# A change to a kernel

A Trainium2 kernel in Tile for eight cores. Each change is traced through the code before it is run; then its result is given, and at the end why.

## The kernel

This version passes the check below.

~~~python
import contextlib
import concourse.bass as bass
import concourse.tile as tile
from concourse import mybir
from concourse.masks import make_identity
DT = mybir.dt
AF = mybir.ActivationFunctionType
ALU = mybir.AluOpType
AX = mybir.AxisListType
ET = mybir.EngineType
BF, F16, F32, F32R, I32 = DT.bfloat16, DT.float16, DT.float32, DT.float32r, DT.int32
NB, NQ, NK, D, L = 4, 100, 1444, 128, 64
NH, HD = 16, 8
E, F = 8, 352
SHIFT = 8.0
SCALE = HD ** -0.5
CORES = ("core_a", "core_b", "hbm")
KMAP = {}
for _s in range(6):
    for _p in range(2):
        KMAP[2 * _s + _p] = (_s if _p == 0 else 4 + _s) if _s < 4 else (8 + (_s - 4) if _p == 0 else 10 + (_s - 4))
def input_shard_spec():
    return {"x": (CORES, None, None), "ctx_512": (CORES, None, None)}
def kernel(tc, ins, outs):
    nc = tc.nc
    out = outs[0]
    x, ctx = ins["x"], ins["ctx_512"]
    V, G, A, T = nc.vector, nc.gpsimd, nc.scalar, nc.tensor
    with (
        tc.sbuf_pool(name="const", bufs=1) as cp,
        tc.sbuf_pool(name="work", bufs=2) as wp,
        tc.sbuf_pool(name="pbuf", bufs=4) as pb,
        tc.tile_pool(name="dram", bufs=1, space=bass.MemoryType.DRAM) as dp,
        contextlib.ExitStack() as stack,
        tc.manual_schedule(engines={ET.PE, ET.Activation, ET.DVE, ET.Pool, ET.SP}),
    ):
        pools = {}
        turn = [0]
        def ring(dtype=F32):
            turn[0] += 1
            return pools["m"].tile([128, 2, 512 if dtype == F32 else 1024], dtype, name="sc", tag=f"sc{turn[0] % 3}", bufs=1)
        def misc_tile(dtype=F32):
            return pools["m"].tile([128, 512 if dtype == F32 else 1024], dtype, name="misc", tag="misc", bufs=1)
        x_sb = cp.tile([NQ, NB, D], BF, name="x_sb")
        zz = cp.tile([128, NB, 12, L], BF, name="zz")
        wq_sb = cp.tile([128, D], BF, name="wq_sb")
        wk_sb = cp.tile([128, 2, L], BF, name="wk_sb")
        wo_sb = cp.tile([128, D], BF, name="wo_sb")
        wg_sb = cp.tile([24, D], BF, name="wg_sb")
        w1T = cp.tile([128, 2, E * F], BF, name="w1T")
        w2_sb = cp.tile([128, E, F], BF, name="w2_sb")
        g2 = cp.tile([128, 2], BF, name="g2")
        wrm = cp.tile([128, 512], BF, name="wrm")
        V.memset(wrm[:], 0.0)
        G.memset(zz[:, :, 11, :], 0.0)
        nc.sync.dma_start(out=x_sb[:, 0, :], in_=x[0, :, :])
        nc.sync.dma_start(out=zz[:, 0, 0:11, :], in_=ctx[0, 0:1408, :].rearrange("(p c) l -> p c l", p=128))
        nc.sync.dma_start(out=wk_sb[:], in_=ins["L0_xattn_Wkv"][:, :].rearrange("(a p) l -> p a l", a=2))
        nc.sync.dma_start(out=wq_sb[:], in_=ins["L0_xattn_Wq"][:, :])
        for par in range(2):
            nc.sync.dma_start(out=zz[64 * par : 64 * par + 36, par::2, 11, :], in_=ctx[par::2, 1408:1444, :].rearrange("b p l -> p b l"))
        nc.sync.dma_start(out=x_sb[:, 1:4, :], in_=x[1:4, :, :].rearrange("b t d -> t b d"))
        nc.sync.dma_start(out=zz[:, 1:4, 0:11, :], in_=ctx[1:4, 0:1408, :].rearrange("b (p c) l -> p b c l", p=128))
        nc.sync.dma_start(out=wo_sb[:], in_=ins["L0_xattn_Wo"][:, :])
        nc.sync.dma_start(out=wg_sb[:], in_=ins["L0_ffn_wqkv"][:, :])
        nc.sync.dma_start(out=g2[:, 0:1], in_=ins["g_xattn"][:].partition_broadcast(128))
        nc.sync.dma_start(out=g2[:, 1:2], in_=ins["g_ffn"][:].partition_broadcast(128))
        nc.sync.dma_start(out=w2_sb[:], in_=ins["L0_ffn_w2"][:, :, :].rearrange("e h f -> h e f"))
        w1d = dp.tile([2, E * F, D], BF, name="w1d")
        for a in range(2):
            nc.sync.dma_start(out=w1d[a].rearrange("(e f) h -> e f h", e=E), in_=ins["L0_ffn_w1"][:, a * F : (a + 1) * F, :])
        for a in range(2):
            nc.sync.dma_start_transpose(w1T[:, a : a + 1, :], w1d[a])
        idf = cp.tile([128, 128], F32, name="idf")
        idb = cp.tile([128, 128], BF, name="idb")
        hmask = cp.tile([128, 4], F32, name="hmask")
        nshift = cp.tile([128, 1], F32, name="nshift")
        nhalf = cp.tile([128, 4], F32, name="nhalf")
        tri = cp.tile([128, 8, 8], F32, name="tri")
        th = cp.tile([128, 2], F32, name="th")
        V.memset(nshift[:], 1.0)
        A.activation(th[:, 0:1], nshift[:], AF.Sqrt)
        make_identity(nc, idf[:])
        V.tensor_copy(idb[:], idf[:])
        V.tensor_reduce(hmask[:], idf[:].rearrange("p (g j d) -> p j g d", g=4, j=4), axis=AX.XY, op=ALU.add)
        V.memset(nhalf[:], -0.5)
        st = cp.tile([NQ, NB, 6], F32, name="st")
        mv = cp.tile([NQ, NB, 2], F32, name="mv")
        ve = cp.tile([NQ, NB], F32, name="ve")
        rs = cp.tile([NQ, NB], F32, name="rs")
        xn = cp.tile([NQ, NB, D], F32, name="xn")
        def rsqrt(dst, v, var, w):
            G.tensor_scalar(v, var, 1e-5, None, op0=ALU.add)
            G.tensor_tensor(dst, v, nhalf[0:NQ, 0:w], op=ALU.pow)
        def ln1_stats(b0, b1):
            for b in range(b0, b1):
                V.bn_stats(st[:, b, :], x_sb[:, b, :])
            for b in range(b0, b1):
                V.bn_aggr(mv[:, b, :], st[:, b, :])
            if b0 == 0:
                A.activation(ve[:, 0:1], mv[:, 0, 1:2], AF.Sqrt, bias=1e-5)
                A.activation(th[:, 0:1], nshift[:], AF.Exp)
                V.reciprocal(rs[:, 0:1], ve[:, 0:1])
            else:
                rsqrt(rs[:, b0:b1], ve[:, b0:b1], mv[:, b0:b1, 1], b1 - b0)
        def ln1_norm(b0, b1):
            for b in range(b0, b1):
                V.tensor_scalar(xn[:, b, :], x_sb[:, b, :], mv[:, b, 0:1], rs[:, b : b + 1], op0=ALU.subtract, op1=ALU.mult)
        def ln1(b0, b1):
            ln1_stats(b0, b1)
            ln1_norm(b0, b1)
        wqT = cp.tile([128, 128], F32, name="wqT")
        woT = cp.tile([128, 128], F32, name="woT")
        wgT = cp.tile([128, 24], F32, name="wgT")
        wkT = cp.tile([128, 128], BF, name="wkT")
        wvT = cp.tile([128, 128], BF, name="wvT")
        kt = [cp.tile([128, 12, 128], F32R, name=f"kt{b}") for b in range(NB)]
        zt = [cp.tile([128, 6, 128], BF, name=f"zt{b}") for b in range(NB)]
        vp = [cp.tile([128, 2, 6, 4, 40], F16, name=f"vp{b}") for b in range(NB)]
        for b in range(NB):
            G.memset(vp[b][:, :, :, :, 16:24], 1.0)
        xnT = cp.tile([128, NB * NQ], F32, name="xnT")
        qm = cp.tile([128, NB, 4, NQ], F32R, name="qm")
        H = (slice(0, 64), slice(64, 128))
        def zt_mm(b, m, s0=0, s1=6):
            for s in range(s0, s1):
                T.transpose(m[:, s * 128 : (s + 1) * 128], zz[:, b, 2 * s : 2 * s + 2, :].rearrange("p a l -> p (a l)"), idb[:])
        def zt_cp(b, m, E2, s0=0, s1=6):
            E2(zt[b][:, s0:s1, :].rearrange("p s k -> p (s k)"), m[:, s0 * 128 : s1 * 128])
        def k_mm(b, s0, s1, banks, o=0):
            for par in range(2):
                T.matmul(banks[par][:, o : o + 128 * (s1 - s0)], wkT[H[par], :], zt[b][H[par], s0:s1, :], start=True, stop=True)
        def v_mm(b, s0, s1, banks, o=0):
            for s in range(s0, s1):
                for par in range(2):
                    T.matmul(banks[par][:, o + 128 * (s - s0) : o + 128 * (s - s0 + 1)], zt[b][H[par], s, :], wvT[H[par], :], start=True, stop=True)
        def k_cp(b, s0, s1, src, E2, par=None):
            n = s1 - s0
            k0 = 0 if s0 == 0 else 8
            if par is None:
                E2(kt[b][:, k0 : k0 + 2 * n, :].rearrange("p (a c) k -> p a (c k)", a=2), src)
            else:
                E2(kt[b][:, k0 + par * n : k0 + (par + 1) * n, :].rearrange("p c k -> p (c k)"), src)
        def v_cp(b, s0, s1, src, E2):
            for lo, d in ((0, 0), (16, 24)):
                E2(
                    vp[b][:, :, s0:s1, :, d : d + 16].rearrange("p a s g m -> p a (s g) m"),
                    src.rearrange("p a (x m) -> p a x m", m=32)[:, :, :, lo : lo + 16],
                )
        def kv_mm(b, i):
            t = ring()
            bk = (t[:, 0, :], t[:, 1, :])
            if i == 1:
                k_mm(b, 0, 4, bk)
            elif i == 2:
                k_mm(b, 4, 6, bk)
                v_mm(b, 4, 6, bk, 256)
            else:
                v_mm(b, 0, 4, bk)
            return t
        def kv_cp(b, i, t):
            c = V.tensor_copy
            if i == 1:
                k_cp(b, 0, 4, t[:], c)
            elif i == 2:
                k_cp(b, 4, 6, t[:, :, 0:256], c)
                v_cp(b, 4, 6, t[:, :, 256:512], c)
            else:
                v_cp(b, 0, 4, t[:], c)
        def s_mm(b, c, h, ps=None):
            ps = ring() if ps is None else ps
            for gg in range(2):
                g = 2 * h + gg
                r = slice(32 * g, 32 * g + 32)
                if c < 11:
                    T.matmul(ps[:, gg, 0:400], kt[b][r, KMAP[c], :], qm[r, b, :, :].rearrange("p j q -> p (j q)"), start=True, stop=True)
                else:
                    for par in range(2):
                        T.matmul(ps[H[par], gg, 0:400], kt[b + par][r, KMAP[11], H[par]], qm[r, b + par, :, :].rearrange("p j q -> p (j q)"), start=True, stop=True)
            return ps
        def s_act(p, h, ps):
            A.activation(p[:, 2 * h : 2 * h + 2, :], ps[:, :, 0:400], AF.Exp, bias=-SHIFT, scale=SCALE)
        def av(os, b, c, p, first, last):
            r0, r1 = (0, 128) if c < 11 else (64 * (b % 2), 64 * (b % 2) + 36)
            for w, (lo, hi, c0) in enumerate(((300, 400, 8), (0, 300, 0))):
                for g in range(4):
                    T.matmul(os[32 * g : 32 * g + 32, lo:hi], vp[b][r0:r1, c % 2, c // 2, g, c0 : c0 + 32], p[r0:r1, g, lo:hi], start=first and w == 0, stop=last, skip_group_check=True)
        w2T = cp.tile([128, 22, 128], BF, name="w2T")
        def small_weights():
            A.activation(th[:], g2[:], AF.Tanh)
            mt = misc_tile(BF)
            T.transpose(mt[:, 0:128], wo_sb[:], idb[:])
            T.transpose(mt[:, 128:152], wg_sb[:], idb[0:24, 0:24])
            V.tensor_scalar(woT[:], mt[:, 0:128], th[:, 0:1], None, op0=ALU.mult)
            V.tensor_copy(wgT[:], mt[:, 128:152])
            G.memset(tri[:], 1.0)
            G.affine_select(out=tri[:], in_=tri[:], pattern=[[1, 8], [-1, 8]], compare_op=ALU.is_gt, fill=0.0, base=0, channel_multiplier=0)
            yield
        def w2_steps():
            for n0 in range(0, 22, 5):
                n1 = min(n0 + 5, 22)
                mt = misc_tile(BF)
                for c in range(n0, n1):
                    T.transpose(mt[:, 128 * (c - n0) : 128 * (c - n0) + 128], w2_sb[:].rearrange("p e f -> p (e f)")[:, c::22], idb[:])
                V.tensor_copy(w2T[:, n0:n1, :].rearrange("p c h -> p (c h)"), mt[:, 0 : (n1 - n0) * 128])
                yield
        x1s = cp.tile([NQ, NB, D], F32, name="x1s")
        xn2b = cp.tile([128, NB, NQ], BF, name="xn2b")
        gateB = cp.tile([128, NB, NQ], BF, name="gateB")
        gsc = cp.tile([NQ, NB], F32, name="gsc")
        res = [cp.tile([128, 2 if i == 0 else 1, D], BF, name=f"res{i}") for i in range(3)]
        for r in res:
            G.memset(r[96:128, :, :], 0.0)
        every = [cp.tile([128, 8, 2 if i == 0 else 1, D], BF, name=f"every{i}") for i in range(3)]
        RES = {0: (0, 0), 1: (0, 1), 2: (1, 0), 3: (2, 0)}
        late_act, now_act, ready3 = [], [], []
        def exp_tanh(dst, src, shape, name):
            t = wp.tile(shape, F32, name=name + "t")
            d = wp.tile(shape, F32, name=name + "d")
            A.activation(t[:], src, AF.Tanh, scale=0.5)
            V.tensor_scalar(d[:], t[:], -1.0, 1.0, op0=ALU.mult, op1=ALU.add)
            V.reciprocal(d[:], d[:])
            V.scalar_tensor_tensor(dst, t[:], 1.0, d[:], op0=ALU.add, op1=ALU.mult)
        late_act, now_act, ready3 = [], [], []
        def post(os, b, tail):
            ps = misc_tile
            osb = wp.tile([128, 400], F32, name="osb")
            V.tensor_copy(osb[:], os[:, 0:400])
            yield
            ot = ps()
            for j in range(4):
                T.transpose(ot[0:NQ, 128 * j : 128 * j + 128], osb[:, NQ * j : NQ * j + NQ], idf[:])
            otv = ot[0:NQ, :].rearrange("p (j g r) -> p j g r", j=4, g=4)
            r = wp.tile([NQ, 4, 4], F32, name="rcp")
            V.reciprocal(r[:, 0:3, :], otv[:, 0:3, :, 16])
            V.reciprocal(r[:, 3, :], otv[:, 3, :, 8])
            on = wp.tile([NQ, 4, 4, 8], F32, name="on")
            for j in range(4):
                o0 = (0, 8, 24, 24)[j]
                V.tensor_tensor(on[:, :, j, :], otv[:, j, :, o0 : o0 + 8], r[:, j, :].unsqueeze(2).to_broadcast([NQ, 4, 8]), op=ALU.mult)
            yield
            mt = ps()
            T.transpose(mt[:, 0:NQ], on[:].rearrange("p g j d -> p (g j d)"), idf[0:NQ, 0:NQ])
            onT = wp.tile([128, NQ], F32, name="onT")
            V.tensor_copy(onT[:], mt[:, 0:NQ])
            yield
            ma = ps()
            T.matmul(ma[0:NQ, 0:128], onT[:], woT[:], start=True, stop=True)
            x1 = x1s[:, b, :]
            V.tensor_tensor(x1, ma[0:NQ, 0:128], x_sb[:, b, :], op=ALU.add)
            st2 = wp.tile([NQ, 6], F32, name="st2")
            mv2 = wp.tile([NQ, 2], F32, name="mv2")
            rs2 = wp.tile([NQ, 1], F32, name="rs2")
            ve2 = wp.tile([NQ, 1], F32, name="ve2")
            V.bn_stats(st2[:], x1)
            V.bn_aggr(mv2[:], st2[:])
            rsqrt(rs2[:], ve2[:], mv2[:, 1:2], 1)
            yield
            xn2 = wp.tile([NQ, D], F32, name="xn2")
            V.tensor_scalar(xn2[:], x1, mv2[:, 0:1], rs2[:], op0=ALU.subtract, op1=ALU.mult)
            yield
            mx = ps()
            T.transpose(mx[:, 0:NQ], xn2[:], idf[0:NQ, 0:NQ])
            xn2T = wp.tile([128, NQ], F32, name="xn2T")
            V.tensor_copy(xn2T[:], mx[:, 0:NQ])
            if tail:
                V.tensor_copy(xn2b[:, b, :], mx[:, 0:NQ])
            else:
                G.tensor_copy(xn2b[:, b, :], xn2T[:])
            if tail:
                ready3.append(1)
            yield
            if not tail:
                yield
            mg = ps()
            T.matmul(mg[0:NQ, 0:24], xn2T[:], wgT[:], start=True, stop=True)
            qkv = wp.tile([NQ, 24], F32, name="qkv")
            V.tensor_copy(qkv[:], mg[0:NQ, 0:24])
            S3 = [NQ, 8, 8]
            pr = wp.tile(S3, F32, name="g_pr")
            mx8 = wp.tile([NQ, 8], F32, name="g_mx")
            V.tensor_tensor(pr[:], qkv[:, 0:8].unsqueeze(2).to_broadcast(S3), qkv[:, 8:16].unsqueeze(1).to_broadcast(S3), op=ALU.mult)
            V.tensor_reduce(mx8[:], pr[:], axis=AX.X, op=ALU.max)
            V.tensor_tensor(pr[:], pr[:], mx8[:].unsqueeze(2).to_broadcast(S3), op=ALU.subtract)
            ex = wp.tile([NQ, 2, 8, 8], F32, name="g_ex")
            if tail:
                yield
                exp_tanh(ex[:, 0, :, :], pr[:], S3, "g_ex")
                yield
            else:
                late_act.append(lambda: A.activation(ex[:, 0, :, :], pr[:], AF.Exp))
                yield
                yield
            nd = wp.tile([NQ, 2, 8], F32, name="g_nd")
            rd = wp.tile([NQ, 8], F32, name="g_rd")
            lg = wp.tile([NQ, 8], F32, name="g_lg")
            V.tensor_tensor(ex[:, 1, :, :], ex[:, 0, :, :], qkv[:, 16:24].unsqueeze(1).to_broadcast(S3), op=ALU.mult)
            V.tensor_reduce(nd[:], ex[:], axis=AX.X, op=ALU.add)
            V.reciprocal(rd[:], nd[:, 0, :])
            if tail:
                yield
            V.tensor_tensor(lg[:], nd[:, 1, :], rd[:], op=ALU.mult)
            m1 = wp.tile([NQ, 1], F32, name="g_m1")
            V.tensor_reduce(m1[:], lg[:], axis=AX.X, op=ALU.max, negate=True)
            el = wp.tile([NQ, 8], F32, name="g_el")
            if tail:
                lm = wp.tile([NQ, 8], F32, name="g_lm")
                V.tensor_scalar(lm[:], lg[:], m1[:], None, op0=ALU.add)
                yield
            else:
                late_act.append(lambda: A.activation(el[:], lg[:], AF.Exp, bias=m1[:]))
                yield
            gab = wp.tile([NQ, 8, 2, 8], F32, name="g_ab")
            num = wp.tile([NQ, 8], F32, name="g_num")
            other = lg[:].unsqueeze(1).to_broadcast(S3)
            own = lg[:].unsqueeze(2).to_broadcast(S3)
            V.tensor_tensor(gab[:, :, 1, :], other, own, op=ALU.is_equal)
            V.tensor_tensor(gab[:, :, 0, :], other, own, op=ALU.is_gt)
            V.tensor_tensor(gab[:, :, 1, :], gab[:, :, 1, :], tri[0:NQ], op=ALU.mult)
            V.tensor_reduce(num[:], gab[:], axis=AX.XY, op=ALU.add)
            if tail:
                yield
                exp_tanh(el[:], lm[:], [NQ, 8], "g_el")
            yield
            gr = wp.tile([NQ, 8, 16], F32, name="g_r")
            S16 = [NQ, 8, 16]
            V.scalar_tensor_tensor(gr[:], num[:].unsqueeze(2).to_broadcast(S16), 2.0, el[:].unsqueeze(2).to_broadcast(S16), op0=ALU.is_lt, op1=ALU.mult)
            yield
            mr = ps()
            T.transpose(mr[:, 0:NQ], gr[:].rearrange("p e i -> p (e i)"), idf[0:NQ, 0:NQ])
            V.tensor_copy(gateB[:, b, :], mr[:, 0:NQ])
            gs = wp.tile([NQ, 1], F32, name="g_s")
            V.tensor_reduce(gs[:], gr[:, :, 0], axis=AX.X, op=ALU.add)
            V.reciprocal(gs[:], gs[:])
            V.tensor_tensor(gsc[:, b : b + 1], gs[:], th[0:NQ, 1:2], op=ALU.mult)
            gated.add(b)
            todo, late[:] = late[:], []
            for a in todo:
                f_gate(*a)
            yield
        FC = [(0, 5), (5, 10), (10, 14), (14, 18), (18, 22)]
        hgs = {}
        def f_mm(b, k, warm=0):
            c0, c1 = FC[k]
            pf = ring()
            if warm:
                T.matmul(pf[:, 0, 0:warm], wrm[:, 0:128], wrm[:, 0:warm], start=True, stop=True)
            for a in range(2):
                for c in range(c0, c1):
                    T.matmul(pf[:, a, (c - c0) * NQ : (c - c0 + 1) * NQ], w1T[:, a, c::22], xn2b[:, b, :], start=True, stop=True)
            return pf
        def f_tanh(b, k, pf):
            n = (FC[k][1] - FC[k][0]) * NQ
            t = wp.tile([128, 5 * NQ], BF, name="f_t")
            A.activation(t[:, 0:n], pf[:, 0, 0:n], AF.Tanh, scale=0.5)
            return t
        def f_act(b, k, pf, t, tail=False):
            c0, c1 = FC[k]
            n = (c1 - c0) * NQ
            if k == 0:
                hgs[b] = wp.tile([128, 22, NQ], BF, name="hg", bufs=4)
            u = wp.tile([128, 5 * NQ], BF, name="f_u")
            h = hgs[b][:, c0:c1, :]
            if tail:
                gsb = wp.tile([128, 5 * NQ], BF, name="f_g")
                A.copy(gsb[:, 0:n], pf[:, 1, 0:n])
                gin = gsb[:, 0:n]
            else:
                gin = pf[:, 1, 0:n]
            V.scalar_tensor_tensor(u[:, 0:n], t[:, 0:n], 1.0, pf[:, 0, 0:n], op0=ALU.add, op1=ALU.mult)
            V.tensor_tensor(h.rearrange("p a q -> p (a q)"), u[:, 0:n], gin, op=ALU.mult)
        gated, late = set(), []
        def f_gate(b, k, E2):
            if b not in gated:
                late.append((b, k, E2))
                return
            c0, c1 = FC[k]
            E2.tensor_tensor(hgs[b][:, c0:c1, :], hgs[b][:, c0:c1, :], gateB[:, b, :].unsqueeze(1).to_broadcast([128, c1 - c0, NQ]), op=ALU.mult)
        def w2_mm(b, py, c0, c1):
            for c in range(c0, c1):
                T.matmul(py[0:NQ, 0:128], hgs[b][:, c, :], w2T[:, c, :], start=c == 0, stop=c == 21)
        def f_out(b, py):
            i, s = RES[b]
            V.scalar_tensor_tensor(res[i][0:NQ, s, :], py[0:NQ, 0:128], gsc[:, b : b + 1], x1s[:, b, :], op0=ALU.mult, op1=ALU.add)
        def f_second(b):
            py = misc_tile()
            w2_mm(b, py, 0, 22)
            f_out(b, py)
            yield
        def send(i):
            n = every[i].shape[2] * D
            ev = every[i][:].rearrange("p r b d -> p r (b d)")
            with tc.collective(replica_groups=[list(range(8))], shared_outs=[ev], sems=1) as cc:
                (recv,) = cc.sems
                inc = cc.remote_dma_broadcast_einops(ev, res[i][:].rearrange("p b d -> p (b d)"), remote_sem=recv, repeat="R p f -> S p R f")
                cc.wait_inc(recv, inc, acquire=[ev])
            b0, b1 = ((0, 2), (2, 3), (3, 4))[i]
            for b in range(b0, b1):
                o = out[:, :, :].rearrange("(r b) t d -> b t r d", b=NB)[b]
                for hf in range(2):
                    (nc.sync if hf else (A if i == 2 else nc.sync)).dma_start(out=o[:, 4 * hf : 4 * hf + 4, :], in_=every[i][0:NQ, 4 * hf : 4 * hf + 4, b - b0, :])
        pools["m"] = stack.enter_context(tc.psum_pool(name="ps", bufs=1))
        def spin(t, *ws):
            for w in ws:
                T.matmul(t[:, 0:w], wrm[:, 0:128], wrm[:, 0:w], start=False, stop=False, skip_group_check=True)
        turn[0] = 1
        s0 = ring()
        V.memset(s0[:, 0, :], 0.0)
        turn[0] = 0
        spin(s0[:, 0, :], *[512] * 6)
        tz = ring(BF)[:, 0, :]
        tw = pools["m"].tile([128, 1024], BF, name="os", bufs=1)
        ln1(0, 1)
        zt_mm(0, tz)
        zt_cp(0, tz, V.tensor_copy)
        for i in range(2):
            for par in range(2):
                T.transpose(tw[H[par], 128 * i : 128 * i + 128], wk_sb[:, i, :], idb[:])
        T.transpose(tw[:, 256:384], wq_sb[:], idb[:])
        spin(s0[:, 0, :], 256)
        tx = misc_tile()
        T.transpose(tx[:, 0:NQ], xn[:, 0, :], idf[0:NQ, 0:NQ])
        V.tensor_copy(wkT[:], tw[:, 0:128])
        A.copy(wqT[:], tw[:, 256:384])
        V.tensor_copy(xnT[:, 0:NQ], tx[:, 0:NQ])
        turn[0] = 2
        tk = ring()
        k_mm(0, 0, 4, (tk[:, 0, :], tk[:, 1, :]))
        tp = misc_tile()
        T.matmul(tp[:, 0:NQ], wqT[:], xnT[:, 0:NQ], start=True, stop=True)
        k_cp(0, 0, 4, tk[:, 0, :], A.copy, 0)
        V.tensor_tensor(qm[:, 0, :, :], tp[:, 0:NQ].unsqueeze(1).to_broadcast([128, 4, NQ]), hmask[:].unsqueeze(2).to_broadcast([128, 4, NQ]), op=ALU.mult)
        A.copy(wvT[:], tw[:, 128:256])
        k_cp(0, 0, 4, tk[:, 1, :], V.tensor_copy, 1)
        spin(s0[:, 0, :], 512, 512, 256)
        left = {}
        oss = {}
        def seq(*gens):
            for g in gens:
                yield from g
        def rest_q():
            ln1_stats(1, 4)
            yield
            yield from z_step(1)
            ln1_norm(1, 4)
            yield
            yield from z_step(2)
            mx = misc_tile()
            for b in range(1, NB):
                T.transpose(mx[:, (b - 1) * NQ : b * NQ], xn[:, b, :], idf[0:NQ, 0:NQ])
            V.tensor_copy(xnT[:, NQ : NB * NQ], mx[:, 0 : 3 * NQ])
            yield
            for b in range(1, NB):
                mq = misc_tile()
                T.matmul(mq[:, 0:NQ], wqT[:], xnT[:, b * NQ : (b + 1) * NQ], start=True, stop=True)
                V.tensor_tensor(qm[:, b, :, :], mq[:, 0:NQ].unsqueeze(1).to_broadcast([128, 4, NQ]), hmask[:].unsqueeze(2).to_broadcast([128, 4, NQ]), op=ALU.mult)
                yield
        def z_step(b):
            m = misc_tile(BF)
            zt_mm(b, m)
            zt_cp(b, m, V.tensor_copy)
            yield
        SS = [(b, c) for b in range(NB) for c in range(12 if b % 2 == 0 else 11)]
        XX = {0: ("K", 0, 3)}
        for n, u in zip([3, 5, 7, 9, 11, 13, 15, 17, 18, 20], [("K", 0, 2)] + [("K", b, i) for b, i in ((1, 1), (1, 3), (1, 2), (2, 1), (3, 1), (3, 2), (3, 3), (2, 3), (2, 2))]):
            XX[n] = u
        FN = []
        for n, u in zip(FN, [("F", b, i) for b in (0, 1, 2) for i in range(5)]):
            XX[n] = u
        N = len(SS)
        state = {}
        gens = [seq(rest_q(), small_weights(), z_step(3), w2_steps())]
        posts, fsec = [], []
        def pop(gens):
            while gens:
                try:
                    next(gens[0])
                    return True
                except StopIteration:
                    gens.pop(0)
            return False
        def pop_posts():
            live = False
            for g in list(posts):
                try:
                    next(g)
                    live = True
                except StopIteration:
                    posts.remove(g)
            return live
        def mm(n, h):
            if n < N:
                state[n, h] = s_mm(*SS[n], h)
        turn[0] = 2
        state[0, 0] = s_mm(*SS[0], 0, s0)
        mm(0, 1)
        pend = []
        oss[0] = pools["m"].tile([128, 512], F32, name="os", bufs=1)
        def finish(last=False):
            while pend:
                if pend[0][1] == 0 and pend[0][0] > 0 and len(pend) == 1 and not last:
                    break
                finish1(*pend.pop(0))
        def finish1(b, c, p):
            if c == 0 and b > 0:
                oss[b] = pools["m"].tile([128, 512], F32, name="os", bufs=1)
            if c < 11:
                av(oss[b], b, c, p, c == 0, False)
            else:
                left[b] = left[b + 1] = p
            if c == (11 if b % 2 == 0 else 10):
                av(oss[b], b, 11, left[b], False, True)
                if b < NB - 1:
                    gp = post(oss[b], b, False)
                    next(gp)
                    posts.append(gp)
        for n in range(N):
            b, c = SS[n]
            X = XX.get(n)
            p = cp.tile([128, 4, 4 * NQ], F16, name=f"pl{b}") if c == 11 else pb.tile([128, 4, 4 * NQ], F16, name="p")
            if X is not None:
                xt = kv_mm(X[1], X[2])
            if pend:
                finish()
            sp = oss[SS[n - 1][0]][:] if n and 0 < SS[n - 1][1] < 10 else None
            mm(n + 1, 0)
            mm(n + 1, 1)
            if n == 0:
                spin(oss[0][:], 400, 400, 400)
            elif X is None and sp is not None:
                spin(sp, 512)
            elif sp is not None:
                spin(sp, 200)
            if X is not None:
                kv_cp(X[1], X[2], xt)
            pop_posts() or pop(gens)
            if n % 12 in (5, 7, 8, 10) and posts:
                pop(gens)
            s_act(p, 0, state.pop((n, 0)))
            s_act(p, 1, state.pop((n, 1)))
            while now_act:
                now_act.pop(0)()
            now_act[:], late_act[:] = late_act[:], []
            pend.append((b, c, p))
        finish(True)
        units = [(b, k) for b in range(NB) for k in range(5)]
        tiles, lag = [], []
        nu = [0]
        def f_ahead(most=3):
            while len(tiles) < most and nu[0] + len(tiles) < len(units):
                b, k = units[nu[0] + len(tiles)]
                if b == 3 and not ready3:
                    return
                tiles.append(f_mm(b, k))
        def f_next():
            if not tiles:
                return False
            b, k = units[nu[0]]
            pf = tiles.pop(0)
            c0, c1 = FC[k]
            n = (c1 - c0) * NQ
            if k == 0:
                hgs[b] = wp.tile([128, 22, NQ], BF, name="hg", bufs=4)
            s = wp.tile([128, 5 * NQ], BF, name="f_t", bufs=4)
            A.activation(s[:, 0:n], pf[:, 0, 0:n], AF.Silu)
            gin = pf[:, 1, 0:n]
            if nu[0] % 4:
                gsb = wp.tile([128, 5 * NQ], BF, name="f_g", bufs=4)
                A.copy(gsb[:, 0:n], gin)
                gin = gsb[:, 0:n]
            E2 = G if nu[0] in (0, 1, 2, 5, 6, 8, 9, 11, 12, 14, 18, 19) else V
            def elementwise():
                V.tensor_tensor(hgs[b][:, c0:c1, :].rearrange("p a q -> p (a q)"), s[:, 0:n], gin, op=ALU.mult)
                f_gate(b, k, E2)
            lag.append(elementwise)
            if len(lag) > 1 or nu[0] == len(units) - 1:
                lag.pop(0)()
            if nu[0] == len(units) - 1:
                lag.pop(0)()
            nu[0] += 1
            return True
        pys = {}
        def second_mm(b):
            pys[b] = misc_tile() if b == 3 else pools["m"].tile([128, 512], F32, name="os", bufs=1)
            w2_mm(b, pys[b], 0, 22)
        todo2 = []
        def later(i):
            while todo2 and todo2[0][0] <= i:
                todo2.pop(0)[1]()
        def out2(b):
            f_out(b, pys.pop(b))
            if b == 1:
                send(0)
            elif b == 2:
                send(1)
        def burn(k):
            t = misc_tile()
            for _ in range(k):
                T.matmul(t[:], wrm[:, 0:128], wrm[:], start=True, stop=True)
        gp = post(oss[3], 3, True)
        next(gp)
        pop_posts()
        f_ahead(1)
        alive, it = True, 0
        while alive or tiles or nu[0] < len(units):
            for rep_ in range(2 if it > 5 else 1):
                u = nu[0]
                if f_next() and u % 5 == 4 and u < 15:
                    todo2.append((it + (3 if it < 6 else 2), lambda b=u // 5: second_mm(b)))
                    todo2.append((it + (4 if it < 6 else 3), lambda b=u // 5: out2(b)))
                if rep_ == 0 and it > 5:
                    f_ahead(2)
            if alive:
                alive = next(gp, "end") != "end"
            later(it)
            f_ahead()
            if nu[0] > 13 and alive:
                burn(3)
            it += 1
        later(999)
        second_mm(3)
        f_out(3, pys.pop(3))
        send(2)
~~~

## The check

Each version is built for the chip and then run in the instruction-level simulator with its race detector on. The run must end, and the outputs must be finite and agree with the reference within bounds. A version can fail by a data race, a semaphore race, a deadlock, NaN or inf, wrong values, a read of memory that it has not written, or a refusal by the build. The simulator fills memory that was never written with NaN and refuses most reads of bytes that still belong to an earlier tile. Tile gives a tile its slot at its first write; tiles of one tag take their slots in the order in which the code first writes them, while other ready work may be reordered; a deadlock over slots is found when the kernel is built.

## Change 1, to the kernel above

~~~diff
--- before.py
+++ after.py
@@ -12,7 +12,8 @@
 NB, NQ, NK, D, L = 4, 100, 1444, 128, 64
 NH, HD = 16, 8
 E, F = 8, 352
-SHIFT = 8.0
+SHIFT = 9.0
+SUM_MIN, SUM_MAX = 0.004, 1e9
 SCALE = HD ** -0.5
 CORES = ("core_a", "core_b", "hbm")
 KMAP = {}
@@ -115,6 +116,8 @@
         wkT = cp.tile([128, 128], BF, name="wkT")
         wvT = cp.tile([128, 128], BF, name="wvT")
         kt = [cp.tile([128, 12, 128], F32R, name=f"kt{b}") for b in range(NB)]
+        ones = cp.tile([128, 2], BF, name="ones")
+        V.memset(ones[:], 1.0)
         zt = [cp.tile([128, 6, 128], BF, name=f"zt{b}") for b in range(NB)]
         vp = [cp.tile([128, 2, 6, 4, 40], F16, name=f"vp{b}") for b in range(NB)]
         for b in range(NB):
@@ -208,10 +211,13 @@
         xn2b = cp.tile([128, NB, NQ], BF, name="xn2b")
         gateB = cp.tile([128, NB, NQ], BF, name="gateB")
         gsc = cp.tile([NQ, NB], F32, name="gsc")
-        res = [cp.tile([128, 2 if i == 0 else 1, D], BF, name=f"res{i}") for i in range(3)]
+        okay = cp.tile([NQ, NB, 16], F32, name="okay")
+        WID = (2 * D + 2, D, D)
+        res = [cp.tile([128, WID[i]], BF, name=f"res{i}") for i in range(3)]
         for r in res:
-            G.memset(r[96:128, :, :], 0.0)
-        every = [cp.tile([128, 8, 2 if i == 0 else 1, D], BF, name=f"every{i}") for i in range(3)]
+            G.memset(r[96:128, :], 0.0)
+        G.memset(res[0][96:128, 2 * D : 2 * D + 2], 1.0)
+        every = [cp.tile([128, 8, WID[i]], BF, name=f"every{i}") for i in range(3)]
         RES = {0: (0, 0), 1: (0, 1), 2: (1, 0), 3: (2, 0)}
         late_act, now_act, ready3 = [], [], []
         def exp_tanh(dst, src, shape, name):
@@ -222,7 +228,7 @@
             V.reciprocal(d[:], d[:])
             V.scalar_tensor_tensor(dst, t[:], 1.0, d[:], op0=ALU.add, op1=ALU.mult)
         late_act, now_act, ready3 = [], [], []
-        def post(os, b, tail):
+        def post(os, b, tail, redo=False):
             ps = misc_tile
             osb = wp.tile([128, 400], F32, name="osb")
             V.tensor_copy(osb[:], os[:, 0:400])
@@ -234,6 +240,11 @@
             r = wp.tile([NQ, 4, 4], F32, name="rcp")
             V.reciprocal(r[:, 0:3, :], otv[:, 0:3, :, 16])
             V.reciprocal(r[:, 3, :], otv[:, 3, :, 8])
+            if not redo:
+                V.tensor_scalar(okay[:, b, :], r[:].rearrange("p a g -> p (a g)"), 1.0 / SUM_MIN, None, op0=ALU.is_lt)
+                V.scalar_tensor_tensor(okay[:, b, :], r[:].rearrange("p a g -> p (a g)"), 1.0 / SUM_MAX, okay[:, b, :], op0=ALU.is_gt, op1=ALU.mult)
+                if b == 3:
+                    V.tensor_reduce(res[0][0:NQ, 2 * D : 2 * D + 1], okay[:], axis=AX.XY, op=ALU.min)
             on = wp.tile([NQ, 4, 4, 8], F32, name="on")
             for j in range(4):
                 o0 = (0, 8, 24, 24)[j]
@@ -381,24 +392,23 @@
                 T.matmul(py[0:NQ, 0:128], hgs[b][:, c, :], w2T[:, c, :], start=c == 0, stop=c == 21)
         def f_out(b, py):
             i, s = RES[b]
-            V.scalar_tensor_tensor(res[i][0:NQ, s, :], py[0:NQ, 0:128], gsc[:, b : b + 1], x1s[:, b, :], op0=ALU.mult, op1=ALU.add)
+            V.scalar_tensor_tensor(res[i][0:NQ, D * s : D * s + D], py[0:NQ, 0:128], gsc[:, b : b + 1], x1s[:, b, :], op0=ALU.mult, op1=ALU.add)
         def f_second(b):
             py = misc_tile()
             w2_mm(b, py, 0, 22)
             f_out(b, py)
             yield
         def send(i):
-            n = every[i].shape[2] * D
-            ev = every[i][:].rearrange("p r b d -> p r (b d)")
+            ev = every[i][:]
             with tc.collective(replica_groups=[list(range(8))], shared_outs=[ev], sems=1) as cc:
                 (recv,) = cc.sems
-                inc = cc.remote_dma_broadcast_einops(ev, res[i][:].rearrange("p b d -> p (b d)"), remote_sem=recv, repeat="R p f -> S p R f")
+                inc = cc.remote_dma_broadcast_einops(ev, res[i][:], remote_sem=recv, repeat="R p f -> S p R f")
                 cc.wait_inc(recv, inc, acquire=[ev])
             b0, b1 = ((0, 2), (2, 3), (3, 4))[i]
             for b in range(b0, b1):
                 o = out[:, :, :].rearrange("(r b) t d -> b t r d", b=NB)[b]
                 for hf in range(2):
-                    (nc.sync if hf else (A if i == 2 else nc.sync)).dma_start(out=o[:, 4 * hf : 4 * hf + 4, :], in_=every[i][0:NQ, 4 * hf : 4 * hf + 4, b - b0, :])
+                    (nc.sync if hf else (A if i == 2 else nc.sync)).dma_start(out=o[:, 4 * hf : 4 * hf + 4, :], in_=every[i][0:NQ, 4 * hf : 4 * hf + 4, D * (b - b0) : D * (b - b0) + D])
         pools["m"] = stack.enter_context(tc.psum_pool(name="ps", bufs=1))
         def spin(t, *ws):
             for w in ws:
@@ -614,10 +624,81 @@
                 alive = next(gp, "end") != "end"
             later(it)
             f_ahead()
-            if nu[0] > 13 and alive:
+            if nu[0] > 13 and 3 not in gated:
                 burn(3)
             it += 1
         later(999)
         second_mm(3)
+        flg = cp.tile([128, 1], BF, name="flg")
+        cnt = cp.tile([1, 1], I32, name="cnt")
+        V.tensor_reduce(flg[:], every[0][:, :, 2 * D], axis=AX.X, op=ALU.min)
+        pc = pools["m"].tile([128, 512], F32, name="os", bufs=1)
+        T.matmul(pc[0:1, 0:1], flg[:], ones[:, 0:1], start=True, stop=True)
         f_out(3, pys.pop(3))
         send(2)
+        V.tensor_copy(cnt[:], pc[0:1, 0:1])
+        def exact():
+            onef = cp.tile([16, 128], F32, name="onef")
+            V.memset(onef[:], 1.0)
+            mxs = cp.tile([NQ, NB, 16], F32, name="mxs")
+            mp = cp.tile([NQ, 2], F32, name="mp")
+            shift = [cp.tile([16, 16, NQ], F32, name=f"shift{b}") for b in range(NB)]
+            for b in range(NB):
+                par = b % 2
+                for h in range(16):
+                    r = slice(32 * (h // 4), 32 * (h // 4) + 32)
+                    q = qm[r, b, h % 4, :]
+                    t, u = ring(), misc_tile()
+                    for lo in (0, 1):
+                        T.matmul(t[0:NQ, lo, :], q, kt[b][r, 4 * lo : 4 * lo + 4, :].rearrange("p c k -> p (c k)"), start=True, stop=True)
+                    T.matmul(u[0:NQ, 0:384], q, kt[b][r, 8:11, :].rearrange("p c k -> p (c k)"), start=True, stop=True)
+                    T.matmul(u[0:NQ, 384:420], q, kt[b][r, 11, 64 * par : 64 * par + 36], start=True, stop=True)
+                    V.tensor_reduce(mp[:, 0:1], t[0:NQ, :, :], axis=AX.XY, op=ALU.max)
+                    V.tensor_reduce(mp[:, 1:2], u[0:NQ, 0:420], axis=AX.X, op=ALU.max)
+                    V.tensor_tensor(mxs[:, b, h : h + 1], mp[:, 0:1], mp[:, 1:2], op=ALU.max)
+                u = misc_tile()
+                T.transpose(u[0:16, 0:NQ], mxs[:, b, :], idf[0:NQ, 0:NQ])
+                mt = wp.tile([16, NQ], F32, name="mt")
+                V.tensor_scalar(mt[:], u[0:16, 0:NQ], -1.0, None, op0=ALU.mult)
+                V.tensor_tensor(shift[b][:], mt[:].unsqueeze(1).to_broadcast([16, 16, NQ]), idf[0:16, 0:16].unsqueeze(2).to_broadcast([16, 16, NQ]), op=ALU.mult)
+            left, units = {}, []
+            for b, c in SS:
+                if c == 0:
+                    os = pools["m"].tile([128, 512], F32, name="os", bufs=1)
+                p = left.setdefault((b, "p"), cp.tile([128, 4, 4 * NQ], F16, name=f"pl{b}x")) if c == 11 else pb.tile([128, 4, 4 * NQ], F16, name="p")
+                for h in range(2):
+                    t = ring()
+                    for gg in range(2):
+                        g = 2 * h + gg
+                        r = slice(32 * g, 32 * g + 32)
+                        for par in range(1 if c < 11 else 2):
+                            hp = slice(0, 128) if c < 11 else H[par]
+                            kk = kt[b + par][r, KMAP[c], :] if c < 11 else kt[b + par][r, KMAP[11], H[par]]
+                            T.matmul(t[hp, gg, 0:400], kk, qm[r, b + par, :, :].rearrange("p j q -> p (j q)"), start=True, stop=False, skip_group_check=True)
+                            T.matmul(t[hp, gg, 0:400], onef[:, hp], shift[b + par][:, 4 * g : 4 * g + 4, :].rearrange("p j q -> p (j q)"), start=False, stop=True, skip_group_check=True)
+                    for r in [(0, 128)] if c < 11 else [(0, 36), (64, 100)]:
+                        A.activation(p[r[0] : r[1], 2 * h : 2 * h + 2, :], t[r[0] : r[1], :, 0:400], AF.Exp, scale=SCALE)
+                if c < 11:
+                    av(os, b, c, p, c == 0, False)
+                if c == (11 if b % 2 == 0 else 10):
+                    av(os, b, 11, left[b - b % 2, "p"], False, True)
+                    gated.discard(b)
+                    for _ in post(os, b, False, True):
+                        while late_act:
+                            late_act.pop(0)()
+            for b in range(NB):
+                for k in range(5):
+                    c0, c1 = FC[k]
+                    n = (c1 - c0) * NQ
+                    pf = f_mm(b, k)
+                    sl = wp.tile([128, 5 * NQ], BF, name="f_t", bufs=4)
+                    A.activation(sl[:, 0:n], pf[:, 0, 0:n], AF.Silu)
+                    V.tensor_tensor(hgs[b][:, c0:c1, :].rearrange("p a q -> p (a q)"), sl[:, 0:n], pf[:, 1, 0:n], op=ALU.mult)
+                    f_gate(b, k, V)
+                second_mm(b)
+                f_out(b, pys.pop(b))
+            for i in range(3):
+                send(i)
+        good = nc.values_load(cnt[:], min_val=0, max_val=128)
+        with tc.If(good < 128, preferred_fallthrough_block=False):
+            exact()
~~~

### Trace

1. Hunks in order.
- `SHIFT = 9.0`, new `SUM_MIN, SUM_MAX`: the Exp bias and two bounds.
- `ones` [128, 2] BF, set by V.
- `okay` [100, 4, 16] F32. `res` and `every` become flat, with widths 258, 128, 128. One more G.memset on `res[0][96:128, 256:258]`.
- `post` gains `redo`, two V compares on `okay`, and for b == 3 a reduce into `res[0][0:NQ, 256:257]`.
- `f_out` and `send`: flat column indices.
- Tail: `burn` condition; `flg`, `cnt`, `pc` (tag "os"); `exact()` under `tc.If(good < 128)`, using tags sc0..2, misc, os and pools const, pbuf, work.

2. SHIFT. `bias=-SHIFT` gives p = exp(score·SCALE − 9). The normaliser in `post` is column 16 or 8 of the same product, so the factor cancels. With scores near zero a sum is about 1444·e⁻⁹ = 0.178, reciprocal about 5.6, inside (1e-9, 250). F16 weights near 1.2e-4 are above the smallest normal 6.1e-5, so ordinary scores lose little. The actual draw is not printed, so whether the branch stays untaken rests on that estimate.

3. `okay`. `r` is [100, 4, 4], flattened to 16. `is_lt` against 250 gives 0 or 1, and the second instruction multiplies by `r > 1e-9` in place. Before the reduce, is `okay` written for all b? The posts for b = 0, 1, 2 were appended during the main loop and popped there; their second step precedes the tail's `post(oss[3], 3, True)`. In the tail `next(gp)` runs the osb copy, and the step at it = 0 emits b = 3's compares and then the reduce. All 64 columns of rows 0..99 are written.

4. Is the flag in `res[0]` before it is sent? `send(0)` is called from `out2(1)`, queued only after u = 9, whereas the reduce is emitted at it = 0. Rows 96..99 of column 256 are first 1.0 from Pool, then overwritten by the reduce; Tile orders that same-tile overlap. This part stands.

5. Who writes every byte of `res[0]`, now [128, 258]?
- Columns 0..255, rows 0..99: `f_out` for b = 0 (0:128) and b = 1 (128:256).
- Rows 96..127, all columns: `G.memset(r[96:128, :], 0.0)`.
- Rows 96..127, columns 256 and 257: the memset to 1.0.
- Rows 0..99, column 256: `V.tensor_reduce(res[0][0:NQ, 2 * D : 2 * D + 1], ...)`.
Column 257, rows 0..95, has no writer: the reduce is one column wide and both memsets start at row 96. Is it read? `cc.remote_dma_broadcast_einops(ev, res[i][:], ...)` takes the full [128, 258], so the send reads 96 two-byte elements that nothing ever wrote. The simulator holds NaN there. The old tile, [128, 2, 128], had no such hole: `f_out` covered rows 0..99 of both slots and the memset covered the rest.

6. Does anything consume column 257 after the broadcast? `flg` reads `every[0][:, :, 2 * D]`, column 256 only; the output DMAs read columns 0..255. So no output becomes NaN through it. The fault is the DMA's own read of unwritten bytes, which the check lists as a failure. It is unconditional, in the first pass, on every core.

7. The flag count. `flg` reduces eight ranks over 128 rows; rows 100..127 hold 1.0. The matmul with `ones[:, 0:1]` sums 128 ones, and `cnt` converts 128.0 to I32. `pc` takes tag "os" after pys[2], whose `out2` ran by `later(999)`. `pc[0:1, 0:1]` is written with start=True before the copy. DVE reads PSUM legally. `acquire=[ev]` orders the `flg` read after arrival. The reduces are min, not add, so no low-precision sum is involved.

8. `burn`. `3 not in gated` becomes false when the last step of post 3 runs, one iteration before `alive` would go false. Only warm-up matmuls disappear; no wait hangs on them.

9. Space. PSUM: three sc tags of two banks, misc, os: eight banks, no new tag. SBUF additions are about 25600 (`shift`) + 6400 (`pl0x`, `pl2x`) + 512 + 256 + 256 + 800 (`mt`, two) and small ones, about 34 KB. The older tiles come to roughly 110 KB const, 13 KB pbuf and 37 KB work, so about 194 KB, below the 208 KiB usable. It fits with margin.

10. `exact()` as built code. Slots 8..10 of `kt` are chunks 8, 10, 9 by KMAP, slot 11 the remainder, so the maxima cover 1024 + 384 + 36 = 1444 keys. `shift[b]` is −max on a diagonal; `onef` over 16 rows adds it to each key row. The `pl` tile is exponentiated only on 0:36 and 64:100, the rows `av` reads for c = 11. `gated.discard(b)` sends gating into `late`, or straight through once `post` has re-added b. `late_act` is emptied after each yield, before its result is used. Shapes agree.

11. One suspicion in `exact`: for g = 1 the `kt` matmul sits in rows 32..63 and the `onef` matmul in rows 0..15, both into bank `t[hp, gg]`. The Trainium skill's PSUM page says two TensorE writes from different row tiles into one bank and quadrant can collide and that software must keep them apart. No wait is printed between them. It executes only if `good < 128`, which step 2 makes unlikely.

12. Collectives inside `tc.If`, and `tc.If` inside `manual_schedule`: the deciding builder lines are left out, so no verdict rests on them.

13. Ranking. The certain one is step 5: `send(0)` reads column 257, rows 0..95, of `res[0]`, never written, on every schedule. The row-tile hazard of step 11 is conditional and later. The remaining doubt is whether the simulator objects to a DMA that only carries such bytes into a column nobody uses; if it does not, the first pass gives correct values and the untaken branch changes nothing. The forecast is a failure as a read of unwritten memory.

Verdict before the run: it reads memory that it has not written, or goes out of bounds (chance of passing: 36 in 100).

### Result

The version read memory that it had not written, or went out of bounds.

~~~text
concourse.bass_interp.WorkerFailure: Worker process crashed during simulation: 1 (exit code 1), 2 (exit code 1), 3 (exit code 1), 5 (exit code 1), 6 (exit code 1), 7 (exit code 1), 8 (exit code 1)
Worker 1 raised RuntimeError: Attempt to read data for sbuf tensor res0_189 (id: 54) accessed memory that's partially uninitialized
(The other workers' errors are in this exception's `raised`, and on stderr.)
~~~

## Trying a fix

Step 5 found it: the message's `res0_189` is `res[0]`, and its "partially uninitialized" part is column 257, rows 0..95, which `send(0)` reads. A repair here writes those 96 elements; a memset also keeps the even row width of 258.

~~~diff
--- before.py
+++ after.py
@@ -218,4 +218,5 @@
             G.memset(r[96:128, :], 0.0)
         G.memset(res[0][96:128, 2 * D : 2 * D + 2], 1.0)
+        V.memset(res[0][0:96, 2 * D + 1 : 2 * D + 2], 1.0)
         every = [cp.tile([128, 8, WID[i]], BF, name=f"every{i}") for i in range(3)]
         RES = {0: (0, 0), 1: (0, 1), 2: (1, 0), 3: (2, 0)}
~~~

All 258 columns of `res[0]` now have a writer on all 128 rows before `send(0)`. The new memset shares no byte with the Pool memsets, the reduce or `f_out`, and takes no space. `res[1]` and `res[2]` were already complete. What remains is the tail that the stop hid: the `cnt` load, the `tc.If` with its collectives, and the row-tile hazard of step 11 should `good` fall below 128. The sums estimated in step 2 make that branch unlikely. Chance of passing: 72 in 100.

The patched version was refused by the build.

~~~text
(Matmult: I-542)Source Kernel "test_kernel:timed_kernel"File "kernel.py",line 182 [INTERNAL_ERROR] [NCC_IXCG864] ISA check failed - Please open a support ticket at https:/issues/new. You may also be able to obtain more information using the 'XLA_IR_DEBUG' and 'XLA_HLO_DEBUG' environment variables.
~~~

### A second try, on top of the first

The first fault is gone: the unwritten read is no longer reported. The build now refuses a matmul, I-542, that the read had hidden. Counting printed lines, 182 is the last matmul of `s_mm`, the `c == 11` case: an F32R product of 64 columns, for `par == 1` written to partitions 64..127. The message gives no field. The Trainium skill's PSUM page says float32r matmuls force col_grp=0xf, so a 64-column tile is likely what the check refuses. That line is older than the change and built before; that the new `tc.If` body, which repeats the form in `exact`, sets it off is only likely. If so, a repair forms these scores without half-width F32R outputs. `zz` slot 11 is zero outside each batch's 36 rows, so full-width products of both batches can accumulate exactly.

~~~diff
--- before.py
+++ after.py
@@ -180,5 +180,5 @@
                 else:
                     for par in range(2):
-                        T.matmul(ps[H[par], gg, 0:400], kt[b + par][r, KMAP[11], H[par]], qm[r, b + par, :, :].rearrange("p j q -> p (j q)"), start=True, stop=True)
+                        T.matmul(ps[:, gg, 0:400], kt[b + par][r, KMAP[11], :], qm[r, b + par, :, :].rearrange("p j q -> p (j q)"), start=par == 0, stop=par == 1)
             return ps
         def s_act(p, h, ps):
@@ -674,7 +674,7 @@
                         r = slice(32 * g, 32 * g + 32)
                         for par in range(1 if c < 11 else 2):
+                            T.matmul(t[:, gg, 0:400], kt[b + par][r, KMAP[c], :], qm[r, b + par, :, :].rearrange("p j q -> p (j q)"), start=par == 0, stop=False, skip_group_check=True)
+                        for par in range(1 if c < 11 else 2):
                             hp = slice(0, 128) if c < 11 else H[par]
-                            kk = kt[b + par][r, KMAP[c], :] if c < 11 else kt[b + par][r, KMAP[11], H[par]]
-                            T.matmul(t[hp, gg, 0:400], kk, qm[r, b + par, :, :].rearrange("p j q -> p (j q)"), start=True, stop=False, skip_group_check=True)
                             T.matmul(t[hp, gg, 0:400], onef[:, hp], shift[b + par][:, 4 * g : 4 * g + 4, :].rearrange("p j q -> p (j q)"), start=False, stop=True, skip_group_check=True)
                     for r in [(0, 128)] if c < 11 else [(0, 36), (64, 100)]:
~~~

Every F32R matmul now has its output start at partition 0, with 128 or 100 columns. For each pair of batches the other half of slot 11 in `kt` is exactly zero, so the accumulated sums keep their values; no tile or byte is added. The doubt is the diagnosis: the refused line built before the change, so the cause may be something else in the build with `tc.If`, which this patch would not touch. Another refused matmul may also follow. Chance of passing: 42 in 100.

The patched version passed the check.

The run confirms that all of `res[0]` is written and that the patched version builds; `exact` was probably never entered, and nothing was run on a chip. The unwritten read is cured, but why the build accepts the rest is unproven: the second try guessed at left-out checks. "The first fault is gone" was premature, since a refused build shows no completed send. Nor is it shown that the read "had hidden" the refusal: as the check is described, the build comes before the run, and change 1 reached the simulator with the same `s_mm` line and the `tc.If` in it. Given up are the half-width F32R products, while the half-width F32 products of `onef` stay; the row-tile hazard of step 11 remains to mend.

## Why change 1 failed

The rule for the first fault comes from the check: most reads of bytes not written are refused, this send's included, whether or not the values are used. Before the change, `f_out` and the memset of rows 96..127 covered all of `res[0]`. By the code, a chip would only carry stale bytes into column 257 of `every[0]`. `flg` reads column 256 and the output DMAs read columns 0..255, so this fault alone would not alter the result; only the checker objects.

The second message is a refused matmul, and its rule is not printed. The unchanged kernel builds with the half-width F32R product in `s_mm`, so that form alone is not what the check forbids. The run shows only that the build accepts the kernel once the `kt` products of `s_mm` and `exact` are all full-width where they were half-width. Their sums stay exact because slot 11 of `kt` is zero outside a batch's 36 columns. Which of the two places mattered, and what in the change or in the first try set the refusal off, was not isolated.

The trace in hindsight. The forecast was right, and step 5 decided it with the hole counted correctly. Step 6 correctly kept it out of the outputs, and the result settles the doubt left in step 13, whether the simulator objects to a DMA that merely carries such bytes. Step 2 rested on inputs and step 12 on builder lines that are not printed. No step foresaw the refused matmul; step 10 weighed shapes, not what the build accepts. The hazard of step 11, a `kt` matmul on rows 32..63 followed by `onef` on rows 0..15 in one bank, is a real row-tile concern by the Trainium skill's PSUM page. The patched version keeps it: `onef` and `shift` still have 16 rows while `kt` is read at rows from 32g. A pass says nothing about it as long as the branch is not taken.

To carry over. When a sent tile is widened and the send takes the whole tile, list each writer by rows and columns and check that together they cover every added column, padding columns that nobody uses included.
